# A change to a kernel

A Trainium2 kernel in Tile for eight cores. Each change is traced through the code before it is run; then its result is given, and at the end why.

## The inputs

From the reference program:

~~~python
kernel_name = 'mk_macaron_d1_jaxref_r4_05bff1'
~~~

The reference program's inputs, by name, type and shape, before any split over the cores:

~~~text
L0_attn_x: bfloat16 [2, 2048, 256]
L0_attn_Wp: bfloat16 [256, 40]
L0_attn_bp: bfloat16 [40]
L0_attn_Wv: bfloat16 [256, 256]
L0_attn_Wo: bfloat16 [256, 256]
L0_ffn_attn_nw: bfloat16 [256]
L0_ffn_attn_nb: bfloat16 [256]
L0_ffn_wg: bfloat16 [256, 8]
L0_ffn_inter_w: bfloat16 [8, 256, 1024]
L0_ffn_inter_b: bfloat16 [8, 1024]
L0_ffn_output_w: bfloat16 [8, 1024, 256]
L0_ffn_output_b: bfloat16 [8, 256]
L0_ffn_res_inter_w: bfloat16 [256, 1024]
L0_ffn_res_inter_b: bfloat16 [1024]
L0_ffn_res_output_w: bfloat16 [1024, 256]
L0_ffn_res_output_b: bfloat16 [256]
L0_ffn_res_coef: bfloat16 [256, 2]
~~~

## The kernel

This version passes the check below. Parts that the changes do not touch are left out, as marked.

~~~python
import concourse.bass as bass
import concourse.tile as tile
from concourse import mybir
F32 = mybir.dt.float32
F16 = mybir.dt.float16
BF16 = mybir.dt.bfloat16
I32 = mybir.dt.int32
U32 = mybir.dt.uint32
ALU = mybir.AluOpType
ACT = mybir.ActivationFunctionType
AX = mybir.AxisListType
GROUPS = [list(range(8))]
CORES = ("core_a", "core_b", "hbm")
def input_shard_spec():
    return {
        "L0_attn_x": ("core_a", ("core_b", "hbm"), None),
        "L0_ffn_inter_w": (CORES, None, None),
        "L0_ffn_inter_b": (CORES, None),
        "L0_ffn_output_w": (CORES, None, None),
        "L0_ffn_output_b": (CORES, None),
    }
class Kernel:
    def __init__(self, tc, ins, outs):
        self.tc, self.nc, self.ins, self.out = tc, tc.nc, ins, outs[0]
    def constants(self, cp):
        nc, ins = self.nc, self.ins
        pid = nc.partition_id()
        xv = ins["L0_attn_x"][0, :, :].rearrange("(i p) c -> p i c", p=128)
        self.xbf = cp.tile([128, 4, 256], BF16, name="xbf")
        self.wgc = cp.tile([128, 2, 10], BF16, name="wgc_bf")
        self.colb = cp.tile([128, 20], BF16, name="colb")
        def column(lo, n, name, eng):
            src = ins[name][:] if len(ins[name].shape) == 1 else ins[name][0, :]
            eng.dma_start(out=self.colb[:, lo:lo + n], in_=src.rearrange("(k p) -> p k", p=128))
        nc.sync.dma_start(out=self.xbf[:, 0:2, :], in_=xv[:, 0:2, :])
        nc.scalar.dma_start(out=self.xbf[:, 2:4, :], in_=xv[:, 2:4, :])
        column(0, 2, "L0_ffn_attn_nw", nc.sync)
        nc.scalar.dma_start(out=self.wgc[:, :, 0:8], in_=ins["L0_ffn_wg"].rearrange("(k p) e -> p k e", p=128))
        column(2, 2, "L0_ffn_attn_nb", nc.sync)
        nc.scalar.dma_start(out=self.wgc[:, :, 8:10], in_=ins["L0_ffn_res_coef"].rearrange("(k p) e -> p k e", p=128))
        late_loads = []
        def load(name, shape, src, late=False):
            t = cp.tile(shape, BF16, name=name)
            if late:
                late_loads.append((t, src))
            else:
                nc.sync.dma_start(out=t[:], in_=src)
            return t
        def load_late(lo, hi):
            for t, src in late_loads[lo:hi]:
                first = t[0:1, 0:1] if len(t.shape) == 2 else t[0:1, 0, 0:1]
                nc.gpsimd.memset(first, 0.0)
                nc.sync.dma_start(out=t[:], in_=src)
        self.load_late = load_late
        column(12, 8, "L0_ffn_res_inter_b", nc.sync)
        self.rw1 = load("rw1", [128, 2, 1024], ins["L0_ffn_res_inter_w"].rearrange("(k p) n -> p k n", p=128))
        column(4, 8, "L0_ffn_inter_b", nc.sync)
        self.ew1 = load("ew1", [128, 2, 1024], ins["L0_ffn_inter_w"].rearrange("o (k p) n -> p (o k) n", p=128), late=True)
        self.ew2 = load("ew2", [128, 8, 256], ins["L0_ffn_output_w"].rearrange("o (k p) n -> p (o k) n", p=128), late=True)
        self.eb2 = load("eb2", [128, 256], ins["L0_ffn_output_b"][0, :].partition_broadcast(128), late=True)
        self.wv = load("wv", [128, 2, 256], ins["L0_attn_Wv"].rearrange("(k p) n -> p k n", p=128), late=True)
        self.wp = load("wp", [128, 2, 40], ins["L0_attn_Wp"].rearrange("(k p) n -> p k n", p=128), late=True)
        self.bp = load("bp", [128, 40], ins["L0_attn_bp"][:].partition_broadcast(128), late=True)
        self.rw2 = load("rw2", [128, 8, 256], ins["L0_ffn_res_output_w"].rearrange("(k p) n -> p k n", p=128), late=True)
        self.rb2 = load("rb2", [128, 256], ins["L0_ffn_res_output_b"][:].partition_broadcast(128), late=True)
        self.wo = load("wo", [128, 2, 256], ins["L0_attn_Wo"].rearrange("(k p) n -> p k n", p=128), late=True)
        ones = cp.tile([128, 128], F32, name="ones")
        nc.gpsimd.memset(ones[:], 1.0)
        def tile(name, shape, dt=F32, fill=None):
            t = cp.tile(shape, dt, name=name)
            if fill is not None:
                nc.gpsimd.memset(t[:], fill)
            return t
        def select(name, dt, op):
            t = tile(name, [128, 128], dt)
            nc.gpsimd.affine_select(out=t[:], in_=ones[:], compare_op=op, fill=0.0, base=0, pattern=[[1, 128]], channel_multiplier=-1)
            return t
        def ramp(ap, step, n, base=0, mult=0):
            nc.gpsimd.iota(ap, pattern=[[step, n]], base=base, channel_multiplier=mult, allow_small_or_imprecise_dtypes=True)
        self.fill = cp.tile([128, 512], BF16, name="fill")
        nc.vector.memset(self.fill[:], 0.5)
        self.idb = select("idb", BF16, ALU.is_equal)
        self.half = tile("half", [128, 4], fill=-0.5)
        self.epsr = tile("epsr", [128, 2], fill=1e-5)
        nc.gpsimd.memset(self.epsr[:, 1:2], 1e-17)
        self.onesb = tile("onesb", [1, 128], BF16, fill=1.0)
        self.ones256b = tile("ones256b", [128, 128], BF16, fill=1.0 / 256.0)
        ones256 = tile("ones256", [128, 128], fill=1.0 / 256.0)
        self.rev8 = tile("rev8", [128, 8])
        ramp(self.rev8[:], -1, 8, base=8)
        self.id16 = select("id16", F16, ALU.is_equal)
        self.id32 = select("id32", F32, ALU.is_equal)
        self.zero = tile("zero", [32, 128], fill=0.0)
        self.io16 = tile("io16", [32, 512], F16)
        ramp(self.io16[:], 1, 512)
        self.g1 = tile("g1", [64, 512], F16)
        self.g3 = tile("g3", [32, 512], F16)
        self.row = tile("row", [64, 130], F16)
        self.nrow = tile("nrow", [32, 130], F16)
        self.cols = tile("cols", [128, 20])
        self.myrev = tile("myrev", [128, 1])
        self.bw = tile("bw", [128, 10])
        self.gh = tile("gh", [128, 2, 10], F16)
        self.gl = tile("gl", [128, 2, 10], F16)
        gw = tile("gw", [128, 2, 10])
        w32 = tile("w32", [128, 2, 10])
        bcol = tile("bcol", [128, 2, 128])
        self.mpre = tile("mpre", [32, 4, 128], F16)
        self.wcol = tile("wcol", [128, 1])
        io32 = tile("io32", [32, 32])
        jcol = tile("jcol", [32, 1])
        wf = tile("wf", [128, 4, 32], F16)
        def setup_gate(ps):
            def scaled(k):
                nc.vector.tensor_scalar(out=gw[:, k, :], in0=w32[:, k, :], scalar1=self.cols[:, k:k + 1], scalar2=None, op0=ALU.mult)
            def shifts(k):
                nc.vector.tensor_copy(bcol[:, k, :], self.cols[:, 2 + k:3 + k].to_broadcast([128, 128]))
            def step0():
                nc.vector.tensor_copy(self.cols[:, 0:4], self.colb[:, 0:4])
                nc.vector.tensor_copy(w32[:], self.wgc[:])
            def step1():
                scaled(0)
                scaled(1)
                self.pm = ps.tile([128, 10], F32, name="pm", tag="sm")
                for k in range(2):
                    nc.tensor.matmul(self.pm[:], lhsT=ones256[:], rhs=gw[:, k, :], start=k == 0, stop=k == 1)
            def step2():
                shifts(0)
                shifts(1)
                self.pmb = ps.tile([128, 10], F32, name="pmb", tag="po", bufs=2)
                for k in range(2):
                    nc.tensor.matmul(self.pmb[:], lhsT=bcol[:, k, :], rhs=w32[:, k, :], start=k == 0, stop=k == 1)
                self.spin(5)
            def step3():
                nc.vector.tensor_tensor(out=gw[:], in0=gw[:], in1=self.pm[:].unsqueeze(1).to_broadcast([128, 2, 10]), op=ALU.subtract)
                nc.vector.tensor_copy(self.gh[:], gw[:])
                nc.vector.tensor_tensor(out=self.gl[:], in0=gw[:], in1=self.gh[:], op=ALU.subtract)
            def step4():
                nc.vector.tensor_copy(self.bw[:], self.pmb[:])
            return step0, step1, step2, step3, step4
        self.setup_gate = setup_gate
        def constants_late():
            self.upper = select("upper", F32, ALU.is_gt)
            self.upperi = select("upperi", F32, ALU.is_ge)
            nc.gpsimd.memset(self.row[32:33, :], 0.0)
            nc.gpsimd.memset(self.row[32:33, 128:129], 1.0)
            ramp(self.row[0:32, 129:130], 0, 1, mult=128)
            ramp(self.nrow[:, 129:130], 0, 1, mult=-128)
            ramp(self.g1[32:33, :], 1, 512)
            ramp(io32[:], 1, 32)
            ramp(jcol[:], 0, 1, mult=1)
            self.ones16 = tile("ones16", [128, 1], F16, fill=1.0)
            self.upper16 = select("upper16", F16, ALU.is_gt)
        self.constants_late = constants_late
        def constants_attention():
            self.causal = select("causal", F16, ALU.is_ge)
            for d in range(5):
                nc.gpsimd.memset(wf[:, :, (1 << d):(2 << d)], sum(2.0 ** -k for k in range(d + 1, 6)) / 5.0)
            nc.gpsimd.memset(wf[:, :, 0:1], 0.0)
            nc.gpsimd.memset(self.snd[:, :, :, 32:33], 1.0)
            nc.gpsimd.memset(self.kf[:, :, 0:1], 1.0)
            nc.gpsimd.memset(self.kt[:], 0.0)
            nc.gpsimd.memset(self.qt[:], 0.0)
        self.constants_attention = constants_attention
        def setup_routing():
            nc.vector.tensor_copy(self.cols[:, 4:20], self.colb[:, 4:20])
            nc.vector.tensor_copy(self.myrev[:], self.rev8[:, bass.ds(pid, 1)])
        self.setup_routing = setup_routing
        def setup_blocks():
            mp4 = tile("mp4", [32, 4])
            nc.vector.tensor_scalar(out=mp4[:], in0=io32[:, bass.ds(pid * 4, 4)], scalar1=jcol[:], scalar2=None, op0=ALU.is_gt)
            nc.vector.tensor_copy(self.mpre[:], mp4[:].unsqueeze(2).to_broadcast([32, 4, 128]))
        self.setup_blocks = setup_blocks
        def setup_wcol(ps):
            pw = ps.tile([128, 128], F16, name="pw", tag="sm")
            nc.tensor.transpose(pw[:], wf[:].rearrange("p a f -> p (a f)"), self.id16[:])
            nc.vector.tensor_copy(self.wcol[:], pw[:, 0:1])
        self.setup_wcol = setup_wcol
    def stat_tiles(self, sp):
        self.st = sp.tile([128, 4, 6], F32, name="st")
        self.mv = sp.tile([128, 4, 2], F32, name="mv")
        self.sq = sp.tile([128, 2, 4], F32, name="sq")
        self.rs = sp.tile([128, 2, 4], F32, name="rs")
        self.nms = sp.tile([128, 4], F32, name="nms")
        self.dum = sp.tile([128, 2], F32, name="dum")
    def bn(self, xt, i):
        self.nc.vector.bn_stats(out=self.st[:, i, :], in_=xt[:, i, :])
    def ag(self, i):
        self.nc.vector.bn_aggr(out=self.mv[:, i, :], in_=self.st[:, i, :])
    def eps(self, lo, hi, e):
        nc = self.nc
        nc.vector.tensor_scalar(out=self.sq[:, e, lo:hi], in0=self.mv[:, lo:hi, 1], scalar1=self.epsr[:, e:e + 1], scalar2=None, op0=ALU.add)
    def pow(self, lo, hi, e):
        self.nc.gpsimd.tensor_tensor(out=self.rs[:, e, lo:hi], in0=self.sq[:, e, lo:hi], in1=self.half[:, lo:hi], op=ALU.pow)
    def neg_mean(self, lo, hi, e):
        self.nc.vector.scalar_tensor_tensor(out=self.nms[:, lo:hi], in0=self.mv[:, lo:hi, 0], scalar=-1.0, in1=self.rs[:, e, lo:hi],
                                            op0=ALU.mult, op1=ALU.mult)
    def spin(self, n, cols=512):
        spun = self.pool.tile([128, 512], F32, name="spun", tag="ph", bufs=3)
        for _ in range(n):
            self.nc.tensor.matmul(spun[:, 0:cols], lhsT=self.fill[:, 0:128], rhs=self.fill[:, 0:cols], start=True, stop=True)
    def load_table(self, func):
        self.nc.scalar.activation(out=self.dum[:, 1:2], in_=self.dum[:, 0:1], func=func)
    def normed(self, z16, xt, i, e):
        self.nc.scalar.activation(out=z16[:, i, :], in_=xt[:, i, :], func=ACT.Identity, scale=self.rs[:, e, i:i + 1], bias=self.nms[:, i:i + 1])
    def send_z(self, cc, n, z16, i):
        zv = self.zall[n][:, :].rearrange("(r i p) c -> i p r c", i=4, p=128)
        return cc.remote_dma_broadcast_einops(zv[i], z16[:, i, :], remote_sem=self.sems[3 * n], repeat="R p c -> S p R c", exact_deps=True)
    def front(self, sp, pp, cc, xt):
        nc = self.nc
        z16 = sp.tile([128, 4, 256], F16, name="z16")
        xp = pp.tile([128, 2, 512], BF16, name="xp", tag="tr", bufs=2)
# ... lines 213 to 217 left out
        xs = sp.tile([128, 2, 512], BF16, name="xs")
# ... lines 219 to 236 left out
        self.normed(z16, xt, 0, 1)
        self.inc_z = self.send_z(cc, 0, z16, 0)
        bn(xt, 3)
        gate[2]()
# ... lines 241 to 245 left out
        pw(3)
        self.inc_z += self.send_z(cc, 0, z16, 1)
        nm(2)
        self.normed(z16, xt, 2, 1)
# ... lines 250 to 254 left out
        lg = pp.tile([128, 4, 10], F32, name="lg", tag="sm")
# ... lines 256 to 260 left out
    def ffn(self, sp, pp, cc, n, xt, z16, lg, finish):
        nc, tc = self.nc, self.tc
        s_z, s_v, s_y = self.sems[3 * n:3 * n + 3]
        zall, yall, vall = self.zall[n], self.yall[n], self.vall[n]
        mv, rs, nms, cols = self.mv, self.rs, self.nms, self.cols
        lgs = sp.tile([128, 4, 10], F32, name="lgs")
        rs_all = rs[:, 1, :].unsqueeze(2).to_broadcast([128, 4, 10])
        if n == 0:
            nc.vector.tensor_tensor(out=lgs[:], in0=lg[:], in1=rs_all, op=ALU.mult)
        else:
            nc.vector.tensor_tensor(out=lgs[:], in0=lg[:], in1=self.lx[:], op=ALU.add)
            nc.vector.tensor_tensor(out=lgs[:], in0=lgs[:], in1=rs_all, op=ALU.mult)
        nc.vector.tensor_tensor(out=lgs[:], in0=lgs[:], in1=self.bw[:].unsqueeze(1).to_broadcast([128, 4, 10]), op=ALU.add)
        mx = sp.tile([128, 4, 2], F32, name="mx")
        nc.vector.tensor_reduce(out=mx[:, :, 0], in_=lgs[:, :, 0:8], axis=AX.X, op=ALU.max)
        oh = sp.tile([128, 4, 8], F32, name="oh")
# ... lines 277 to 280 left out
        vme = sp.tile([128, 4], F32, name="vme")
        nc.vector.tensor_reduce(out=vme[:], in_=oh[:], axis=AX.X, op=ALU.max)
        inc_v = cc.remote_dma_broadcast_einops(vall[:], vme[:], remote_sem=s_v, repeat="R p f -> S p R f")
        for i in (2, 3):
            self.inc_z += self.send_z(cc, n, z16, i)
        if n == 0:
            self.load_late(0, 3)
        cc.wait_inc(s_v, inc_v, acquire=[vall[:]])
        zt = pp.tile([128, 2, 512], F16, name="zt", tag="tr", bufs=2)
        for i in range(4):
# ... lines 291 to 294 left out
        at16 = sp.tile([128, 2, 512], F16, name="at16")
        def affine(dst, src, k, eng):
            if eng is nc.scalar:
                nc.scalar.activation(out=dst, in_=src, func=ACT.Identity, scale=cols[:, k:k + 1], bias=cols[:, 2 + k:3 + k])
            else:
                nc.vector.tensor_scalar(out=dst, in0=src, scalar1=cols[:, k:k + 1], scalar2=cols[:, 2 + k:3 + k], op0=ALU.mult, op1=ALU.add)
        self.spin(4)
        affine(at16[:, 0, :], zt[:, 0, :], 0, nc.scalar)
# ... lines 303 to 305 left out
        hr = sp.tile([128, 8, 512], F16, name="hid")
        def res1(m):
            ph = pp.tile([128, 512], F32, name="ph", bufs=3)
            for k in range(2):
                nc.tensor.matmul(ph[:], lhsT=self.rw1[:, k, m * 128:(m + 1) * 128], rhs=at16[:, k, :], start=k == 0, stop=k == 1)
            nc.scalar.activation(out=hr[:, m, :], in_=ph[:], func=ACT.Gelu_apprx_tanh, bias=cols[:, 12 + m:13 + m])
        pos = []
        def res2(h):
            pos.append(pp.tile([128, 2, 256], F32, name="pr", tag="tr", bufs=2))
            for u in range(2):
                for k in range(8):
                    i = 2 * h + u
                    nc.tensor.matmul(pos[h][:, u, :], lhsT=hr[:, k, i * 128:(i + 1) * 128], rhs=self.rw2[:, k, :], start=k == 0, stop=k == 7)
        res1(0)
        vflat = vall[:].rearrange("p r i -> p (r i)")
        vt = pp.tile([32, 128], F32, name="vt", tag="sm")
        nc.tensor.transpose(vt[:], vflat, self.id32[:])
        mt = sp.tile([32, 128], F32, name="mt")
        nc.vector.tensor_scalar(out=mt[:], in0=vt[:], scalar1=self.myrev[0:32, :], scalar2=None, op0=ALU.is_equal)
        cum = sp.tile([32, 128], F32, name="cum")
        nc.vector.tensor_tensor_scan(out=cum[:], data0=mt[:], data1=self.zero[:], initial=0.0, op0=ALU.add, op1=ALU.add)
        res1(1)
        pb = pp.tile([32, 2], F32, name="pb", tag="sm")
# ... lines 329 to 332 left out
        row, nrow, g1, g3 = self.row, self.nrow, self.g1, self.g3
        nc.gpsimd.tensor_scalar(out=nrow[:, 0:128], in0=cum[:], scalar1=-1.0, scalar2=0.0, op0=ALU.mult, op1=ALU.add)
        nc.vector.tensor_copy(row[0:32, 0:128], cum[:])
        nc.vector.tensor_scalar(out=g1[0:32, :], in0=self.io16[:], scalar1=pb[:, 0:1], scalar2=None, op0=ALU.is_ge)
# ... lines 337 to 339 left out
        ct = sp.tile([128, 4], F32, name="ct")
        tok = sp.tile([128, 4], U32, name="tok")
        junk = sp.tile([128, 128], F16, name="junk")
        xe = sp.tile([128, 4, 256], F16, name="xe")
        sels = []
        for h in range(2):
            sel = pp.tile([128, 2, 256], F32, name="sel", tag="tr", bufs=2)
# ... lines 347 to 351 left out
        for h, sel in enumerate(sels):
            for u in range(2):
                c = 2 * h + u
                nc.vector.tensor_scalar(out=junk[:], in0=sel[:, u, 0:128], scalar1=sel[:, u, 128:129], scalar2=None,
                                        op0=ALU.is_le, op1=ALU.add, accum_out=ct[:, c:c + 1])
                nc.vector.tensor_tensor(out=tok[:, c:c + 1], in0=sel[:, u, 129:130], in1=ct[:, c:c + 1], op=ALU.add)
        cc.wait_inc(s_z, self.inc_z, acquire=[zall[:, :]])
        for c in range(4):
            nc.gpsimd.indirect_dma_start(out=xe[:, c, :], out_offset=None, in_=zall[:, :],
# ... lines 361 to 363 left out
        oha = sp.tile([128, 8, 32], F16, name="oha")
        nc.vector.tensor_tensor(out=oha[:], in0=vflat.unsqueeze(1).to_broadcast([128, 8, 32]),
                                in1=self.rev8[:].unsqueeze(2).to_broadcast([128, 8, 32]), op=ALU.is_equal)
        oho = sp.tile([128, 4, 8], F16, name="oho")
# ... lines 368 to 376 left out
        pc = pp.tile([32, 8], F32, name="pc", tag="sm")
        for e in range(8):
            nc.tensor.matmul(pc[:, e:e + 1], lhsT=oha[:, e, :], rhs=self.ones16[:], start=True, stop=True)
        cnt = sp.tile([32, 8], F16, name="cnt")
        nc.vector.tensor_copy(cnt[:], pc[:])
        ae = sp.tile([128, 2, 512], F16, name="ae")
        he = sp.tile([128, 8, 512], F16, name="hide")
        ye = sp.tile([128, 4, 256], F16, name="ye")
        def load_half(h):
            xt_ = pp.tile([128, 2, 256], F16, name="xet", tag="tr", bufs=2)
            for u in range(2):
                for k in range(2):
                    nc.tensor.transpose(xt_[:, k, u * 128:(u + 1) * 128], xe[:, 2 * h + u, k * 128:(k + 1) * 128], self.id16[:])
            sl_ = slice(h * 256, (h + 1) * 256)
            for k in range(2):
                affine(ae[:, k, sl_], xt_[:, k, :], k, nc.vector)
        def first(h, m):
            ph = pp.tile([128, 256], F32, name="pf", tag="ph", bufs=3)
            for k in range(2):
                nc.tensor.matmul(ph[:], lhsT=self.ew1[:, k, m * 128:(m + 1) * 128], rhs=ae[:, k, h * 256:(h + 1) * 256],
                                 start=k == 0, stop=k == 1)
            nc.scalar.activation(out=he[:, m, h * 256:(h + 1) * 256], in_=ph[:], func=ACT.Gelu_apprx_tanh, bias=cols[:, 4 + m:5 + m])
        yv = yall[:, :].rearrange("(r i p) c -> i p r c", i=4, p=128)
        inc_y = 0
        def send_y(po, c):
            nc.vector.tensor_tensor(out=ye[:, c, :], in0=po[:, c % 2, :], in1=self.eb2[:], op=ALU.add)
            return cc.remote_dma_broadcast_einops(yv[c], ye[:, c, :], remote_sem=s_y, repeat="R p c -> S p R c", exact_deps=True)
        pse = {}
        def seconds(h, k):
            if k == 0:
                pse[h] = pp.tile([128, 2, 256], F32, name="po", bufs=2)
            for u in range(2):
                c = 2 * h + u
                nc.tensor.matmul(pse[h][:, u, :], lhsT=he[:, k, c * 128:(c + 1) * 128], rhs=self.ew2[:, k, :],
                                 start=k == 0 and u == 0, stop=k == 7, skip_group_check=True)
# ... lines 412 to 416 left out
        pl = pp.tile([128, 4, 8], F32, name="pl", tag="sm")
# ... lines 418 to 420 left out
        lsel = sp.tile([128, 4, 8], F32, name="lsel")
        nc.vector.tensor_tensor(out=lsel[:], in0=pl[:], in1=oho[:], op=ALU.mult)
        loc = sp.tile([128, 4], F32, name="loc")
        nc.vector.tensor_reduce(out=loc[:], in_=lsel[:], axis=AX.X, op=ALU.add)
        sl = sp.tile([128, 4], F32, name="sl")
        nc.vector.tensor_scalar(out=sl[:], in0=vme[:], scalar1=-512.0, scalar2=4096.0, op0=ALU.mult, op1=ALU.add)
        slot = sp.tile([128, 4], U32, name="slot")
        nc.vector.scalar_tensor_tensor(out=slot[:], in0=loc[:], scalar=511.0, in1=sl[:], op0=ALU.min, op1=ALU.add)
        nc.vector.tensor_reduce(out=mx[:, :, 1], in_=lgs[:, :, 8:10], axis=AX.X, op=ALU.max)
        es = sp.tile([128, 4, 10], F32, name="es")
        nc.vector.tensor_tensor(out=es[:, :, 0:8], in0=lgs[:, :, 0:8], in1=mx8, op=ALU.subtract)
        nc.vector.tensor_tensor(out=es[:, :, 8:10], in0=lgs[:, :, 8:10], in1=mx[:, :, 1:2].to_broadcast([128, 4, 2]), op=ALU.subtract)
        bsc = sp.tile([128, 4, 2], F32, name="bsc")
        nc.vector.tensor_scalar(out=bsc[:, :, 0], in0=rs[:, 0, :], scalar1=0.5, scalar2=1.0, op0=ALU.mult, op1=ALU.add)
        nc.vector.scalar_tensor_tensor(out=bsc[:, :, 1], in0=mv[:, :, 0], scalar=-0.5, in1=rs[:, 0, :], op0=ALU.mult, op1=ALU.mult)
        base = sp.tile([128, 4, 256], F32, name="base")
        for i in range(4):
            nc.gpsimd.tensor_scalar(out=base[:, i, :], in0=xt[:, i, :], scalar1=bsc[:, i, 0:1], scalar2=bsc[:, i, 1:2], op0=ALU.mult, op1=ALU.add)
        for m in range(2, 18):
            if m < 16:
# ... lines 441 to 448 left out
        sm = sp.tile([128, 4, 2], F32, name="sms")
        nc.vector.tensor_reduce(out=sm[:, :, 0], in_=es[:, :, 0:8], axis=AX.X, op=ALU.add)
        nc.vector.tensor_reduce(out=sm[:, :, 1], in_=es[:, :, 8:10], axis=AX.X, op=ALU.add)
        nc.vector.reciprocal(sm[:], sm[:])
        hc0 = sp.tile([128, 4], F32, name="hc0")
        wm = sp.tile([128, 4], F32, name="wm")
        nc.vector.scalar_tensor_tensor(out=hc0[:], in0=es[:, :, 8], scalar=0.5, in1=sm[:, :, 1], op0=ALU.mult, op1=ALU.mult)
        nc.vector.scalar_tensor_tensor(out=wm[:], in0=es[:, :, 9], scalar=0.5, in1=sm[:, :, 1], op0=ALU.mult, op1=ALU.mult)
        nc.vector.tensor_tensor(out=wm[:], in0=wm[:], in1=sm[:, :, 0], op=ALU.mult)
        nc.vector.scalar_tensor_tensor(out=wm[:], in0=loc[:], scalar=512.0, in1=wm[:], op0=ALU.is_lt, op1=ALU.mult)
        for i in range(4):
            nc.vector.scalar_tensor_tensor(out=base[:, i, :], in0=self.rb2[:], scalar=hc0[:, i:i + 1], in1=base[:, i, :],
                                           op0=ALU.mult, op1=ALU.add)
        res2(0)
        if n == 0:
# ... lines 464 to 466 left out
        if n == 0:
            self.spin(10)
        cc.wait_inc(s_y, inc_y, acquire=[yall[:, :]])
        me = sp.tile([128, 4, 256], F16, name="me")
        for i in range(4):
            nc.gpsimd.indirect_dma_start(out=me[:, i, :], out_offset=None, in_=yall[:, :],
                                         in_offset=bass.IndirectOffsetOnAxis(ap=slot[:, i:i + 1], axis=0))
        for i in range(4):
            nc.vector.scalar_tensor_tensor(out=base[:, i, :], in0=pos[i // 2][:, i % 2, :], scalar=hc0[:, i:i + 1], in1=base[:, i, :],
                                           op0=ALU.mult, op1=ALU.add)
        finish(me, wm, base)
    def setup_lead(self, sp, pp):
        nc = self.nc
        pm = pp.tile([128, 512], F32, name="pm2", tag="ph", bufs=3)
        self.wvc = sp.tile([128, 2, 256], F16, name="wvc")
        self.wpc = sp.tile([128, 2, 40], F16, name="wpc")
        for w, o, wc, n in ((self.wp, 256, self.wpc, 40), (self.wv, 0, self.wvc, 256)):
            for k in range(2):
                nc.tensor.matmul(pm[:, o:o + n], lhsT=self.ones256b[:], rhs=w[:, k, :], start=k == 0, stop=k == 1)
        pms = sp.tile([128, 296], F32, name="pms")
        nc.scalar.activation(out=pms[:], in_=pm[:, 0:296], func=ACT.Copy)
        for w, o, wc, n in ((self.wp, 256, self.wpc, 40), (self.wv, 0, self.wvc, 256)):
            nc.gpsimd.tensor_tensor(out=wc[:], in0=w[:], in1=pms[:, o:o + n].unsqueeze(1).to_broadcast([128, 2, n]), op=ALU.subtract)
    def lead_turn(self, sp, pp, i):
        nc = self.nc
        ht = pp.tile([128, 2, 128], F16, name="ht", tag="tr", bufs=2)
        for k in range(2):
            nc.tensor.transpose(ht[:, k, :], self.h16[:, i, k * 128:(k + 1) * 128], self.id16[:])
        hts = sp.tile([128, 2, 128], F16, name="hts", bufs=4)
        nc.scalar.activation(out=hts[:], in_=ht[:], func=ACT.Copy)
        return hts
    def lead_product(self, pp, hts):
        nc = self.nc
        pv = pp.tile([128, 512], F32, name="pv", tag="ph", bufs=3)
        for k in range(2):
            nc.tensor.matmul(pv[:, 256:296], lhsT=hts[:, k, :], rhs=self.wpc[:, k, :], start=k == 0, stop=k == 1)
        for k in range(2):
            nc.tensor.matmul(pv[:, 0:256], lhsT=hts[:, k, :], rhs=self.wvc[:, k, :], start=k == 0, stop=k == 1)
        return pv
    def lead_values(self, pv, i, eng):
        nc, rs = self.nc, self.rs[:, 0, i:i + 1]
        out, src = self.snd[:, :, i, 0:32], pv[:, 0:256].rearrange("p (h d) -> p h d", h=8)
        if eng is nc.scalar:
            nc.scalar.activation(out=out, in_=src, func=ACT.Copy, scale=rs)
        else:
            nc.vector.tensor_scalar(out=out, in0=src, scalar1=rs, scalar2=None, op0=ALU.mult)
    def lead_paths(self, sp, pv, i):
        nc = self.nc
        lin = sp.tile([128, 40], F32, name="lin", bufs=2)
        nc.vector.scalar_tensor_tensor(out=lin[:], in0=pv[:, 256:296], scalar=self.rs[:, 0, i:i + 1], in1=self.bp[:], op0=ALU.mult, op1=ALU.add)
        nc.scalar.activation(out=self.snd[:, :, i, 33:38], in_=lin[:].rearrange("p (h d) -> p h d", h=8), func=ACT.Tanh, scale=0.5)
    def exchange_heads(self, cc):
        snd = self.snd
        s = self.sems[6]
        inc = cc.remote_dma_broadcast_einops(self.rcv[:].rearrange("p (r i) f -> p r (i f)", r=8), snd[:].rearrange("p s i f -> p s (i f)"),
                                             remote_sem=s, rearrange="R P S F -> S P R F")
        cc.wait_inc(s, inc, acquire=[self.rcv[:]])
    def attend(self, sp, pp, ppool):
        nc, kf, kt, qt, rcv, cs = self.nc, self.kf, self.kt, self.qt, self.rcv, self.cs
        offs = [0, 512, 1024, 896]
        def features(eng, b):
            t = slice(16 * b, 16 * b + 16)
            for d in range(5):
                w = 1 << d
                eng.tensor_tensor(out=kf[:, t, w:2 * w], in0=kf[:, t, 0:w],
                                        in1=rcv[:, t, 33 + d:34 + d].to_broadcast([128, 16, w]), op=ALU.mult)
        def flip(t0, n, pk):
            for x in range(n):
                nc.tensor.transpose(pk[0:32, x, :], kf[:, t0 + x, :], self.id16[:])
        def take(t0, n, pk, x=0):
            nc.vector.tensor_copy(qt[0:32, t0:t0 + n, :], pk[0:32, x:x + n, :])
        def keys(t0, n, eng):
            eng.tensor_scalar(out=kt[0:32, t0:t0 + n, :], in0=qt[0:32, t0:t0 + n, :], scalar1=self.wcol[0:32, :], scalar2=0.0, op0=ALU.mult, op1=ALU.add)
        def bounded(step):
            if step == 0:
                self.okc = sp.tile([128, 2], F32, name="okc")
                nc.vector.tensor_reduce(out=self.okc[:, 0:1], in_=rcv[:, :, 33:38], axis=AX.XY, op=ALU.max, apply_absolute_value=True)
                self.okh = sp.tile([128, 1], F16, name="okh")
                nc.vector.tensor_scalar(out=self.okh[:], in0=self.okc[:, 0:1], scalar1=1.0, scalar2=None, op0=ALU.is_le)
                t = pp.tile([1, 1], F32, name="tp")
                nc.tensor.matmul(t[:], lhsT=self.okh[:], rhs=self.ones16[:], start=True, stop=True)
                self.okn = sp.tile([1, 1], I32, name="okn")
                nc.vector.tensor_copy(self.okn[:], t[:])
            else:
                self.bounded = nc.values_load(self.okn[:], engines=self.branching, min_val=0, max_val=128)
        chunks = []
# ... lines 553 to 555 left out
        avs = pp.tile([128, 2, 4, 64], F32, name="av", bufs=1)
        def score(n):
# ... lines 558 to 561 left out
            def mm(dst, j, lo):
                nc.tensor.matmul(dst, lhsT=kt[:, j, :], rhs=qall[:, lo:512], start=True, stop=True)
            s = psum[n] = pp.tile([128, 2, 512], F32, name="s", bufs=3)
# ... lines 565 to 568 left out
            elif c == "b":
                mm(s[:, 0, 0:256], q0 + 2, 256)
            else:
                for u in range(2):
                    mm(s[:, u, :], 16 * b + c + u, 0)
        def exponent(n):
            nb, c = chunks[n]
            if nb not in state:
                state[nb] = (ppool.tile([128, 12, 512], F16, name="full"), ppool.tile([128, 1280], F16, name="diag"))
# ... lines 578 to 583 left out
            elif c == "b":
                nc.scalar.activation(out=diag[:, 1024:1280], in_=s[:, 0, 0:256], func=ACT.Exp)
                nc.vector.tensor_tensor(out=diag[:, 1024:1152], in0=diag[:, 1024:1152], in1=self.causal[:], op=ALU.mult)
            else:
                nc.scalar.activation(out=full[:, c:c + 2, :], in_=s[:], func=ACT.Exp)
        def values(n):
# ... lines 590 to 595 left out
            if c == "a" or c == "b":
                for t in ((0, 1, 3) if c == "a" else (2,)):
                    for i in range(t, 4):
                        o = offs[t] + (i - t) * 128
                        todo.append((i, diag[:, o:o + 128], 4 * Q + t))
            else:
                todo = [(i, full[:, c + u, i * 128:(i + 1) * 128], c + u) for u in range(2) for i in range(4)]
            av = avs[:, nb % 2]
# ... lines 604 to 606 left out
            if final:
                q0 = 16 * b + 4 * Q
                rc = ppool.tile([128, 4, 1], F32, name="rc")
                nc.vector.reciprocal(rc[:], av[:, :, 32:33])
                nc.vector.tensor_tensor(out=cs[:, q0:q0 + 4, :], in0=av[:, :, 0:32], in1=rc[:].to_broadcast([128, 4, 32]), op=ALU.mult)
        def x_logits(step):
            if step < 4:
                part = (self.h16, self.l16)[step // 2]
                t = pp.tile([128, 2, 256], F16, name="tp")
                for u in range(2):
                    i = 2 * (step % 2) + u
                    for k in range(2):
                        nc.tensor.transpose(t[:, k, u * 128:(u + 1) * 128], part[:, i, k * 128:(k + 1) * 128], self.id16[:])
                if step % 2 == 0:
                    self.xs2[step // 2] = sp.tile([128, 2, 512], F16, name="xs2%d" % (step // 2))
                lo = 256 * (step % 2)
                nc.vector.tensor_copy(self.xs2[step // 2][:, :, lo:lo + 256], t[:])
            elif step == 4:
                t = pp.tile([128, 4, 10], F32, name="tp")
# ... lines 626 to 632 left out
            elif step == 5:
                t = pp.tile([128, 2, 256], BF16, name="tp")
# ... lines 635 to 637 left out
                self.wot = sp.tile([128, 2, 256], BF16, name="wot")
                nc.vector.tensor_copy(self.wot[:], t[:])
            else:
                t = pp.tile([128, 2, 10], F32, name="tp")
# ... lines 642 to 649 left out
        pka = pp.tile([128, 4, 512], F16, name="pka", tag="s", bufs=3)
        pkb = pp.tile([128, 16, 128], F16, name="pkb", tag="s", bufs=3)
# ... lines 652 to 659 left out
        pk = pp.tile([128, 8, 128], F16, name="tp")
# ... lines 661 to 666 left out
        def later(x):
            tiles[x] = pp.tile([128, 8, 128], F16, name="tp")
            flip(16 + 4 * x, 4, tiles[x])
            take(16 + 4 * x, 4, tiles[x])
            keys(16 + 4 * x, 4, nc.gpsimd)
        for x in range(4):
            steps[3 + 2 * x] = lambda x=x: later(x)
        for x in range(7):
            steps[11 + x] = lambda x=x: x_logits(x)
        N = len(chunks)
        steps[18] = lambda: bounded(0)
        steps[20] = lambda: bounded(1)
        for n in range(N):
            exponent(n)
            if n in (0, 1):
                steps[n]()
            if n + 2 < N:
                score(n + 2)
            if n > 0:
                values(n - 1)
            if n > 1 and n in steps:
                steps[n]()
        values(N - 1)
    def attend_shifted(self, sp, pp):
        nc, tc, kt, qt, rcv, cs = self.nc, self.tc, self.kt, self.qt, self.rcv, self.cs
        at = sp.tile([128, 2048], F32, name="at")
        nc.gpsimd.iota(at[:], pattern=[[1, 2048]], base=0, channel_multiplier=0, allow_small_or_imprecise_dtypes=True)
        last = sp.tile([128, 16], F32, name="last")
        nc.gpsimd.iota(last[:], pattern=[[128, 16]], base=0, channel_multiplier=1, allow_small_or_imprecise_dtypes=True)
        low = sp.tile([128, 2048], F32, name="low")
        top = sp.tile([128, 2], F32, name="top")
        row = sp.tile([128, 16, 128], F16, name="prow")
        turned = sp.tile([128, 16, 128], F16, name="pturn")
        with tc.For_i(0, 2) as b:
            with tc.For_i(0, 16) as j:
                nc.vector.tensor_scalar(out=low[:], in0=at[:], scalar1=last[:, bass.ds(j, 1)], scalar2=-3e38, op0=ALU.is_gt, op1=ALU.mult)
                for h in range(2):
                    s = pp.tile([128, 2, 512], F32, name="s", bufs=3)
                    for x in range(2):
                        nc.tensor.matmul(s[:, x, :], lhsT=qt[:, bass.ds(b * 16 + j, 1), :].rearrange("f o t -> f (o t)"),
                                         rhs=kt[:, bass.ds(b * 16 + (8 * h + 4 * x), 4), :].rearrange("f o t -> f (o t)"), start=True, stop=True)
                    part = low[:, h * 1024:(h + 1) * 1024]
                    nc.vector.tensor_tensor(out=part, in0=s[:].rearrange("p a k -> p (a k)"), in1=part, op=ALU.add)
                nc.vector.tensor_reduce(out=top[:, 0:1], in_=low[:], axis=AX.X, op=ALU.max)
                nc.vector.tensor_scalar(out=top[:, 1:2], in0=top[:, 0:1], scalar1=-1.0, scalar2=None, op0=ALU.mult)
                nc.scalar.activation(out=row[:].rearrange("p a k -> p (a k)"), in_=low[:], func=ACT.Exp, bias=top[:, 1:2])
                t = pp.tile([128, 16, 128], F16, name="s", bufs=3)
                for x in range(16):
                    nc.tensor.transpose(t[:, x, :], row[:, x, :], self.id16[:])
                nc.vector.tensor_copy(turned[:], t[:])
                av = pp.tile([128, 2, 4, 64], F32, name="av", bufs=1)
                for x in range(16):
                    nc.tensor.matmul(av[:, 0, 0, 0:33], lhsT=turned[:, x, :], rhs=rcv[:, bass.ds(b * 16 + x, 1), 0:33].rearrange("p o f -> p (o f)"),
                                     start=x == 0, stop=x == 15)
                nc.vector.reciprocal(top[:, 1:2], av[:, 0, 0, 32:33])
                nc.vector.tensor_scalar(out=cs[:, bass.ds(b * 16 + j, 1), :].rearrange("p o f -> p (o f)"), in0=av[:, 0, 0, 0:32], scalar1=top[:, 1:2],
                                        scalar2=None, op0=ALU.mult)
    def merge(self, sp, pp, cc, xt, xo):
        nc = self.nc
        s = self.sems[7]
        inc = cc.remote_dma_broadcast_einops(self.cr[:].rearrange("p r i d -> p r (i d)"), self.cs[:].rearrange("p (s i) d -> p s (i d)", s=8),
                                             remote_sem=s, rearrange="R P S F -> S P R F")
        cc.wait_inc(s, inc, acquire=[self.cr[:]])
        z16 = sp.tile([128, 4, 256], F16, name="z16")
        lg = pp.tile([128, 4, 10], F32, name="lg", tag="sm")
        ctss = []
        self.spin(5)
        cta = sp.tile([128, 4, 2, 4, 32], F16, name="cta")
        for i in range(4):
            nc.vector.tensor_copy(cta[:, i], self.cr[:, :, i, :].rearrange("p (k r) d -> p k r d", k=2))
        def turn(i):
            pt = pp.tile([128, 2, 128], F16, name="pt", tag="tr", bufs=2)
            for k in range(2):
                nc.tensor.transpose(pt[:, k, :], cta[:, i, k, :, :].rearrange("p r d -> p (r d)"), self.id16[:])
            cts = sp.tile([128, 2, 128], F16, name="cts", bufs=4)
            nc.scalar.activation(out=cts[:], in_=pt[:], func=ACT.Copy)
            ctss.append(cts)
        def project(i):
            cts = ctss[i]
            po = pp.tile([128, 256], F32, name="pq", tag="po", bufs=2)
            for k in range(2):
                nc.tensor.matmul(po[:], lhsT=cts[:, k, :], rhs=self.wo[:, k, :], start=k == 0, stop=k == 1)
            nc.vector.tensor_tensor(out=xo[:, i, :], in0=po[:], in1=xt[:, i, :], op=ALU.add)
        bn, ag = lambda i: self.bn(xo, i), self.ag
        def root(i):
            self.eps(i, i + 1, 1)
            self.pow(i, i + 1, 1)
        def norm(i):
            self.neg_mean(i, i + 1, 1)
            self.normed(z16, xo, i, 1)
        turn(0)
        turn(1)
        project(0)
        bn(0)
        turn(2)
        project(1)
        ag(0)
        bn(1)
        root(0)
        turn(3)
        project(2)
        ag(1)
        bn(2)
        root(1)
        project(3)
        ag(2)
        norm(0)
        self.inc_z = self.send_z(cc, 1, z16, 0)
        bn(3)
        root(2)
        norm(1)
        ag(3)
        self.inc_z += self.send_z(cc, 1, z16, 1)
        root(3)
        norm(2)
        norm(3)
        for i in range(4):
            for t, g in enumerate((self.wgh, self.wgl)):
                for k in range(2):
                    nc.tensor.matmul(lg[:, i, :], lhsT=ctss[i][:, k, :], rhs=g[:, k, :], start=t == 0 and k == 0, stop=t == 1 and k == 1)
        self.spin(6)
        return z16, lg
    def run(self):
        nc, tc = self.nc, self.tc
        eng = mybir.EngineType
        order = dict(engines={eng.PE, eng.Activation, eng.DVE, eng.Pool})
        self.order = [(0, 3), (0, 0), (0, 2), (0, 1), (1, 0), (1, 3), (1, 1), (1, 2)]
        with tc.sbuf_pool(name="cp", bufs=1) as cp, tc.sbuf_pool(name="sp", bufs=1) as sp:
            self.zall = [nc.dram_tensor("zall%d" % n, [4096, 256], F16) for n in range(2)]
            self.yall = [nc.dram_tensor("yall%d" % n, [4096, 256], F16) for n in range(2)]
            self.vall = [cp.tile([128, 8, 4], F32, name="vall%d" % n) for n in range(2)]
            self.snd = cp.tile([128, 8, 4, 38], F16, name="snd")
            self.rcv = cp.tile([128, 32, 38], F16, name="rcv")
            self.cs = cp.tile([128, 32, 32], F16, name="cs")
            self.cr = cp.tile([128, 8, 4, 32], F16, name="cr")
            self.kf = cp.tile([128, 32, 32], F16, name="kf")
            self.kt = cp.tile([128, 32, 128], F16, name="kt")
            self.qt = cp.tile([128, 32, 128], F16, name="qt")
            self.lx = cp.tile([128, 4, 10], F32, name="lx")
            self.wgh = cp.tile([128, 2, 10], F16, name="wgh")
            self.wgl = cp.tile([128, 2, 10], F16, name="wgl")
            self.xs2 = {}
            every = cp.tile([128, 8, 4, 256], BF16, name="every")
            x1 = self.x1 = cp.tile([128, 4, 256], F32, name="x1")
            x2 = cp.tile([128, 4, 256], F32, name="x2")
            self.h16 = cp.tile([128, 4, 256], F16, name="h16")
            self.l16 = cp.tile([128, 4, 256], F16, name="l16")
            fin = cp.tile([128, 4, 256], BF16, name="fin")
            shared = [a[:, :] for a in self.zall + self.yall] + [v[:] for v in self.vall]
            shared += [self.rcv[:], self.cr[:], every[:]]
            with tc.collective(replica_groups=GROUPS, shared_outs=shared, sems=12) as cc:
                self.sems = cc.sems
                with tc.psum_pool(name="psf0", bufs=1, reuse_waits="tile") as pp, tc.manual_schedule(**order):
                    self.stat_tiles(sp)
                    self.pool = pp
                    self.constants(cp)
                    nc.vector.memset(self.dum[:], 0.0)
                    self.load_table(ACT.Gelu_apprx_tanh)
                    z16, lg = self.front(sp, pp, cc, self.xbf)
                    def finish0(me, wm, base):
                        def total(i):
                            nc.vector.scalar_tensor_tensor(out=x1[:, i, :], in0=me[:, i, :], scalar=wm[:, i:i + 1], in1=base[:, i, :],
                                                           op0=ALU.mult, op1=ALU.add)
                        bn, ag = lambda i: self.bn(x1, i), self.ag
                        def root(lo, hi):
                            self.eps(lo, hi, 0)
                            self.pow(lo, hi, 0)
                        def half(i):
                            nc.scalar.activation(out=self.h16[:, i, :], in_=x1[:, i, :], func=ACT.Copy)
                        turn = lambda i: self.lead_turn(sp, pp, i)
                        product = lambda t: self.lead_product(pp, t)
                        values = lambda pv, i: self.lead_values(pv, i, nc.scalar)
                        paths = lambda pv, i: self.lead_paths(sp, pv, i)
                        total(0)
                        half(0)
                        bn(0)
                        t0 = turn(0)
                        p0 = product(t0)
                        total(1)
                        half(1)
                        ag(0)
                        bn(1)
                        t1 = turn(1)
                        p1 = product(t1)
                        ag(1)
                        root(0, 2)
                        total(2)
                        half(2)
                        bn(2)
                        t2 = turn(2)
                        p2 = product(t2)
                        values(p0, 0)
                        ag(2)
                        root(2, 3)
                        total(3)
                        nc.gpsimd.tensor_copy(self.h16[:, 3, :], x1[:, 3, :])
                        bn(3)
                        paths(p0, 0)
                        values(p1, 1)
                        t3 = turn(3)
                        ag(3)
                        root(3, 4)
                        paths(p1, 1)
                        p3 = product(t3)
                        values(p2, 2)
                        paths(p2, 2)
                        paths(p3, 3)
                        self.lead_values(p3, 3, nc.vector)
                    self.ffn(sp, pp, cc, 0, self.xbf, z16, lg, finish0)
                    self.exchange_heads(cc)
                    self.spin(8)
                with tc.psum_pool(name="psa", bufs=1, reuse_waits="tile") as pp, tc.sbuf_pool(name="pp", bufs=2) as ppool, tc.manual_schedule(**order):
                    self.branching = mybir.ALL_ENGINES
                    self.attend(sp, pp, ppool)
                    with tc.If(self.bounded < 128):
                        self.attend_shifted(sp, pp)
                    self.load_table(ACT.Gelu_apprx_tanh)
                with tc.psum_pool(name="psf1", bufs=1, reuse_waits="tile") as pp, tc.manual_schedule(**order):
                    self.pool = pp
                    z16, lg = self.merge(sp, pp, cc, x1, x2)
                    o = self.out.rearrange("b t d -> (b t) d").rearrange("(r i p) d -> p i r d", r=8, p=128)
                    def finish1(me, wm, base):
                        for i in range(4):
                            emit1(i, me, wm, base)
                    def emit1(i, me, wm, base):
                        nc.vector.scalar_tensor_tensor(out=fin[:, i, :], in0=me[:, i, :], scalar=wm[:, i:i + 1], in1=base[:, i, :],
                                                       op0=ALU.mult, op1=ALU.add)
                        s = self.sems[8 + i]
                        inc = cc.remote_dma_broadcast_einops(every[:, :, i, :], fin[:, i, :], remote_sem=s, repeat="R p c -> S p R c")
                        cc.wait_inc(s, inc, acquire=[every[:, :, i, :]])
                        (nc.sync if i % 2 == 0 else nc.scalar).dma_start(out=o[:, i, :, :], in_=every[:, :, i, :])
                    self.ffn(sp, pp, cc, 1, x2, z16, lg, finish1)
def kernel(tc, ins, outs):
    Kernel(tc, ins, outs).run()
~~~

## The check

Each version is built for the chip and then run in the instruction-level simulator with its race detector on. The run must end, and the outputs must be finite and agree with the reference within bounds. A version can fail by a data race, a semaphore race, a deadlock, NaN or inf, wrong values, a read of memory that it has not written, or a refusal by the build. The simulator fills memory that was never written with NaN and refuses most reads of bytes that still belong to an earlier tile. Tile gives a tile its slot at its first write; tiles of one tag take their slots in the order in which the code first writes them, while other ready work may be reordered; a deadlock over slots is found when the kernel is built.

## Change 1, to the kernel above

~~~diff
--- before.py
+++ after.py
@@ -1,6 +1,7 @@
 import concourse.bass as bass
 import concourse.tile as tile
 from concourse import mybir
+from concourse.replica_groups import get_cc_xor_peer_info
 F32 = mybir.dt.float32
 F16 = mybir.dt.float16
 BF16 = mybir.dt.bfloat16
@@ -786,6 +787,18 @@
                     nc.tensor.matmul(lg[:, i, :], lhsT=ctss[i][:, k, :], rhs=g[:, k, :], start=t == 0 and k == 0, stop=t == 1 and k == 1)
         self.spin(6)
         return z16, lg
+    def to_rank_0(self, cc, every, part):
+        for arm in self.tc.SwitchCoreId([mybir.EngineType.Pool], n=128):
+            r = arm.logical % 8
+            for i in part:
+                s = self.sems[8 + i]
+                if r:
+                    to = get_cc_xor_peer_info(arm.logical, r)
+                    cc.remote_dma(every[:, r, i, :], every[:, 0, i, :], remote_sem=s, pid=to.peer_pid, routing_id=to.peer_routing_id,
+                                  dma_engine_mask=to.peer_dma_mask)
+                else:
+                    inc = sum(get_cc_xor_peer_info(arm.logical ^ x, x).peer_dma_mask.bit_count() for x in range(1, 8))
+                    cc.wait_inc(s, inc, acquire=[every[:, 1:8, i, :]])
     def run(self):
         nc, tc = self.nc, self.tc
         eng = mybir.EngineType
@@ -811,7 +824,6 @@
             x2 = cp.tile([128, 4, 256], F32, name="x2")
             self.h16 = cp.tile([128, 4, 256], F16, name="h16")
             self.l16 = cp.tile([128, 4, 256], F16, name="l16")
-            fin = cp.tile([128, 4, 256], BF16, name="fin")
             shared = [a[:, :] for a in self.zall + self.yall] + [v[:] for v in self.vall]
             shared += [self.rcv[:], self.cr[:], every[:]]
             with tc.collective(replica_groups=GROUPS, shared_outs=shared, sems=12) as cc:
@@ -886,15 +898,13 @@
                     z16, lg = self.merge(sp, pp, cc, x1, x2)
                     o = self.out.rearrange("b t d -> (b t) d").rearrange("(r i p) d -> p i r d", r=8, p=128)
                     def finish1(me, wm, base):
-                        for i in range(4):
-                            emit1(i, me, wm, base)
-                    def emit1(i, me, wm, base):
-                        nc.vector.scalar_tensor_tensor(out=fin[:, i, :], in0=me[:, i, :], scalar=wm[:, i:i + 1], in1=base[:, i, :],
-                                                       op0=ALU.mult, op1=ALU.add)
-                        s = self.sems[8 + i]
-                        inc = cc.remote_dma_broadcast_einops(every[:, :, i, :], fin[:, i, :], remote_sem=s, repeat="R p c -> S p R c")
-                        cc.wait_inc(s, inc, acquire=[every[:, :, i, :]])
-                        (nc.sync if i % 2 == 0 else nc.scalar).dma_start(out=o[:, i, :, :], in_=every[:, :, i, :])
+                        for part in ((0, 1), (2,), (3,)):
+                            for i in part:
+                                nc.vector.scalar_tensor_tensor(out=every[:, 0, i, :], in0=me[:, i, :], scalar=wm[:, i:i + 1], in1=base[:, i, :],
+                                                               op0=ALU.mult, op1=ALU.add)
+                            self.to_rank_0(cc, every, part)
+                            for i in part:
+                                (nc.sync if i % 2 == 0 else nc.scalar).dma_start(out=o[:, i, :, :], in_=every[:, :, i, :])
                     self.ffn(sp, pp, cc, 1, x2, z16, lg, finish1)
 def kernel(tc, ins, outs):
     Kernel(tc, ins, outs).run()
~~~

### Trace

1. The diff, hunk by hunk.
   - It imports `get_cc_xor_peer_info`.
   - It adds `to_rank_0`. A Pool switch runs over 128 core ids with `r = arm.logical % 8`. A non-zero `r` sends `every[:, 0, i, :]` to `every[:, r, i, :]` on a peer with `sems[8 + i]`. An arm with `r` equal to 0 waits on that semaphore and acquires `every[:, 1:8, i, :]`.
   - It removes `fin`, BF16 [128, 4, 256].
   - `finish1` now writes its sum into `every[:, 0, i, :]`, calls `to_rank_0` for parts (0, 1), (2,) and (3,), then stores `every[:, :, i, :]` to `o[:, i, :, :]` on sync or scalar. The broadcast to all eight cores and its wait on every core are gone.

2. Space. `fin` took 4*256*2 = 2048 bytes per partition and is released. No tile is added, and no PSUM tag changes.

3. Operands of the new sum. `every` is BF16 [128, 8, 4, 256]. `every[:, 0, i, :]` is [128, 256] and contiguous over the last 256 elements. The operation runs on the Vector engine with `me` F16, `wm` a [128, 1] F32 scalar and `base` F32, all in SBUF. Only the output address differs from the old `fin[:, i, :]`, and its dtype is the same. The operand is legal.

4. Does the sender reach the right peer? For logical id 5, `r` is 5, and 5 xor 5 is 0. For id 13, `r` is 5, and 13 xor 5 is 8, which is rank 0 of its block of eight. For id 7 the peer is again 0. The landing block is `r`, so ids 1 to 7 write blocks 1 to 7 on rank 0. These are disjoint from one another and from block 0, which rank 0's own Vector engine writes. No two writes overlap.

5. Does rank 0's count match? The wait adds `get_cc_xor_peer_info(arm.logical ^ x, x).peer_dma_mask.bit_count()` for x = 1 to 7. For x = 3 on id 0 that is `get_cc_xor_peer_info(3, 3)`, the very call made by sender 3. The seven terms are therefore the seven masks used. The Trainium skill's DMA page says that each participating engine posts its own +1, and that only the full count shows that all data landed. One +1 per mask bit fits that statement, although the body of `remote_dma` is not printed. Each semaphore 8 to 11 has one wait, for the sum of all seven senders, so no subset of increments meets it.

6. Can the parts deadlock? In part (0, 1), senders issue i = 0 and then i = 1 without waiting on the peer in the printed lines. Rank 0 waits on semaphore 8 and then on 9. Parts (2,) and (3,) repeat this with 10 and 11. Rank 0 sends nothing here that others need, and the senders' gathers of `me` rest on the earlier `s_y` exchange, which finished beforehand on each core. No cycle forms. A wait on Pool in rank 0 delays later Pool work only.

7. Is the source stable while it is sent? Block 0 of turn i is written once, by Vector, and is then read by the remote DMA and by the output DMA. Two reads do not conflict. The next sum writes `every[:, 0, 2, :]`, which is a different byte range. The remote DMA follows the Vector write through Tile's dependency on the same slice. On rank 0 the output DMA reads the acquired blocks 1 to 7 and its own block 0. All eight blocks are then valid there, so rank 0's `o[:, i, :, :]` is complete.

8. Who writes blocks 1 to 7 on ranks 1 to 7? The output line stands outside the switch: `dma_start(out=o[:, i, :, :], in_=every[:, :, i, :])`. It therefore runs on every core over all eight blocks. Take rank 3, i = 0:
   - `every[:, 0, 0, :]` was written by Vector.
   - `every[:, 1:8, 0, :]` needs a writer. Every remote write in `to_rank_0` targets rank 0. The removed broadcast, `repeat="R p c -> S p R c"`, was the only line that filled these blocks on the other ranks.
   - No memset of `every` is printed. The tile comes from `cp` with `bufs=1` and its own name, so no earlier tile's data is there by right.
   
   The same holds for i = 1, 2 and 3. Seven of the eight blocks on each of seven cores are read unwritten.

9. What do those reads give? The check says that never-written memory is filled with NaN. On rank 3 the store puts NaN into rows of blocks 1 to 7 of its own output, and puts rank 3's result into the rows of block 0, which are rank 0's tokens. Does a line limit the output to rank 0? `self.out` is `outs[0]` on each core, and no guard surrounds the store. The helper's name shows the intent that only rank 0's copy matters, but whether the check compares that copy alone is not shown in the kernel. If it did, the values would be those of the old version.

10. The removed waits. The four `cc.wait_inc` calls on each core went with the broadcast. On ranks 1 to 7 nothing arrives on semaphores 8 to 11, so no wait is missing for arriving data. What is lost is the data itself.

11. Weighing. Rank 0's route closes: its peers, blocks and counts agree. On ranks 1 to 7 the output DMA reads blocks that nothing has written, on every schedule, and carries NaN into their outputs. The one opening for a pass is a check that looks only at rank 0 and does not object to NaN elsewhere. The unguarded store against a check that demands finite outputs makes NaN the forecast, ahead of a refused read of unwritten memory.

Verdict before the run: it produces NaN or inf (chance of passing: 42 in 100).

### Result

The version read memory that it had not written, or went out of bounds.

~~~text
concourse.bass_interp.WorkerFailure: Worker process crashed during simulation: 2 (exit code 1), 4 (exit code 1), 5 (exit code 1), 7 (exit code 1)
Worker 2 raised RuntimeError: Attempt to read data for sbuf tensor every_112 (id: 18) accessed memory that's partially uninitialized
(The other workers' errors are in this exception's `raised`, and on stderr.)
~~~

## Why change 1 failed

Another version passed the same check. Against the failing version:

~~~diff
--- before.py
+++ after.py
@@ -26,6 +26,7 @@
     def constants(self, cp):
         nc, ins = self.nc, self.ins
         pid = nc.partition_id()
+        self.rank = nc.sync.partition_id()
         xv = ins["L0_attn_x"][0, :, :].rearrange("(i p) c -> p i c", p=128)
         self.xbf = cp.tile([128, 4, 256], BF16, name="xbf")
         self.wgc = cp.tile([128, 2, 10], BF16, name="wgc_bf")
@@ -903,8 +904,9 @@
                                 nc.vector.scalar_tensor_tensor(out=every[:, 0, i, :], in0=me[:, i, :], scalar=wm[:, i:i + 1], in1=base[:, i, :],
                                                                op0=ALU.mult, op1=ALU.add)
                             self.to_rank_0(cc, every, part)
-                            for i in part:
-                                (nc.sync if i % 2 == 0 else nc.scalar).dma_start(out=o[:, i, :, :], in_=every[:, :, i, :])
+                        with tc.If(self.rank < 1):
+                            for i in range(4):
+                                nc.sync.dma_start(out=o[:, i, :, :], in_=every[:, :, i, :])
                     self.ffn(sp, pp, cc, 1, x2, z16, lg, finish1)
 def kernel(tc, ins, outs):
     Kernel(tc, ins, outs).run()
~~~

After the change, `to_rank_0` sends `every[:, 0, i, :]` to `every[:, r, i, :]` with `r` = 1 to 7, on the peer found by xor with `r`, which is rank 0. Ranks 1 to 7 receive nothing. Each holds only block 0, written by its own Vector engine. The wait is announced only in the `else` arm, which rank 0 takes; the join pads the other arms up to that count, so on ranks 1 to 7 it does not stop the store, and no arm writes blocks 1 to 7 there. The store stands outside the switch and runs on every core: `dma_start(out=o[:, i, :, :], in_=every[:, :, i, :])`. It reads eight blocks where one is written, which matches "partially uninitialized" for `every_112`. The crashed workers 2, 4, 5 and 7 are all non-zero ranks. The message names only the tensor, but `every` is a local of `run`, which is printed whole, and this store is the only line that reads its blocks 1 to 7.

In the kernel before the change, the broadcast that the change removed, `repeat="R p c -> S p R c"`, filled all eight blocks on every core. `with tc.If(self.rank < 1):`, with `self.rank = nc.sync.partition_id()`, now lets only rank 0 store, so the bad read is gone, not hidden.

The deciding rule, that a read of unwritten memory is refused, comes from the check's text and the message. Whether a chip's result would be harmed is unclear: stale bytes would go to the outputs of ranks 1 to 7 (not run), and whether those outputs matter or share storage with rank 0's is not printed.

The trace in hindsight. Step 8 decided it and reached the real cause: seven of eight blocks are unwritten on seven cores.

Step 11 ranked "NaN" ahead "of a refused read of unwritten memory"; the message shows the refused read came first, so step 9's "the store puts NaN into rows" was not reached.

Step 6 is false where it says "A wait on Pool in rank 0 delays later Pool work only": by default `cc.wait_inc` executes nothing, and it is the later accesses of `every[:, 1:8, i, :]` that wait.

Step 9's doubt whether only rank 0's copy counts does not save the version, and step 11's "one opening for a pass" is not one, because the read itself is refused, as the check's text says, whichever outputs are compared. Step 5 rests on the unprinted body of `remote_dma`; the later pass fits its count.

To carry over. When a broadcast to all cores becomes a send to one rank, list every later read of the receive buffer and check that it runs only on the rank that still receives those blocks, or reads only blocks that its own core has written. The checker refuses the read itself, before any output is compared.
